# A change to a kernel

A Trainium2 kernel in raw Bass. Each change is traced through the code before it is run; then its result is given, and at the end why.

## The inputs

From the reference program:

~~~python
kernel_name = 'mk_seq_postln_d4_jaxref_r8_9b6edc'
~~~

The reference program's inputs, by name, type and shape:

~~~text
L0_attn_hidden_states: float32 [2, 512, 512]
L0_attn_w_qkv: float32 [768, 512]
L0_attn_b_qkv: float32 [768]
L0_attn_w_dense: float32 [512, 512]
L0_attn_b_dense: float32 [512]
L0_ffn_Wq: float32 [64, 512]
L0_ffn_Wr: float32 [48, 64]
L0_ffn_aux_keys: float32 [128, 64]
L0_ffn_aux_values: float32 [128, 512]
L0_ffn_Wvd: float32 [32, 512]
L0_ffn_Wvu: float32 [512, 32]
L0_ffn_Wu1: float32 [128, 512]
L0_ffn_bu1: float32 [128]
L0_ffn_Wu2: float32 [1, 128]
L0_ffn_bu2: float32 [1]
L0_ffn_gate_w1: float32 []
L0_ffn_gate_bias: float32 []
L0_ffn_log_rel: float32 [128]
L1_attn_Wq: float32 [4096, 512]
L1_attn_Wk: float32 [1024, 512]
L1_attn_Wv: float32 [1024, 512]
L1_attn_Wo: float32 [512, 4096]
L1_ffn_Wg: float32 [1376, 512]
L1_ffn_Wu: float32 [1376, 512]
L1_ffn_Wd: float32 [512, 1376]
L1_ffn_ag: float32 [1376]
L1_ffn_au: float32 [1376]
L1_ffn_ad: float32 [512]
L2_attn_Wq: float32 [512, 512]
L2_attn_bq: float32 [512]
L2_attn_Wk: float32 [512, 512]
L2_attn_bk: float32 [512]
L2_attn_Wv: float32 [512, 512]
L2_attn_bv: float32 [512]
L2_attn_Wo: float32 [512, 512]
L2_attn_bo: float32 [512]
L2_ffn_gate_w: float32 [8, 512]
L2_ffn_base_w: float32 [512, 512]
L2_ffn_base_b: float32 [512]
L2_ffn_lora_A: float32 [8, 16, 512]
L2_ffn_lora_B: float32 [8, 512, 16]
L3_attn_wq: float32 [512, 512]
L3_attn_wk: float32 [512, 128]
L3_attn_wv: float32 [512, 128]
L3_attn_wo: float32 [512, 512]
L3_ffn_w1q: float32 [1376, 128]
L3_ffn_a1: float32 [2, 512]
L3_ffn_b1: float32 [1376, 2]
L3_ffn_w3q: float32 [1376, 128]
L3_ffn_a3: float32 [2, 512]
L3_ffn_b3: float32 [1376, 2]
L3_ffn_w2q: float32 [512, 344]
L3_ffn_a2: float32 [2, 1376]
L3_ffn_b2: float32 [512, 2]
~~~

## The kernel

This version passes the check below. Parts that the changes do not touch are left out, as marked.

~~~python
from contextlib import ExitStack
import numpy as np
import concourse.bass as bass
from concourse import mybir
F32 = mybir.dt.float32
BF16 = mybir.dt.bfloat16
F32R = mybir.dt.float32r
U32 = mybir.dt.uint32
ALU = mybir.AluOpType
ACT = mybir.ActivationFunctionType
AX = mybir.AxisListType
P = 128
NB = 2
T = 512
NT = T // P
D = 512
NC = D // P
EPS = 1e-5
MASKED = -1e30
TAKEN = -3e38
NH, HD = 32, 16
GROUPS = 8
SR = 6 * HD
MR = 3
# ... lines 25 to 32 left out
    def __init__(self, sem, name, per=0):
        self.sem, self.name, self.per, self.total = sem, name, per, 0
    def at(self, n):
        return Signal.batch * self.per + n
# ... lines 37 to 41 left out
    def __init__(self, both):
        self.both = both
# ... lines 44 to 46 left out
    def __init__(self, whole, before):
        self.whole, self.sem, self.before = whole, whole.sem, before
    def at(self, n):
        return self.before + n
class Steps:
    def __init__(self, eng, sig):
        self.eng, self.sig, self.n = eng, sig, 0
    def done(self, ins):
        self.n += 1
        ins.then_inc(self.sig.sem, 1)
        return self.n
    def wait(self, n=None):
        self.eng.wait_ge(self.sig.sem, self.n if n is None else n)
    def link(self, ins):
        self.done(ins)
        self.wait()
def build(nc, d, out):
# ... lines 64 to 68 left out
    def sb(name, shape, dt=F32, where=None):
        return (where or ctx).enter_context(nc.sbuf_tensor(name, shape, dt))
    with ctx:
        PS = ctx.enter_context(nc.psum_tensor("PS", [P, 8, 512], F32))
        XBB = sb("XBB", [P, NB, NT, D])
        XTT = sb("XTT", [P, NB, NC, T])
        XB, XT = PerBatch(XBB), PerBatch(XTT)
        ident_masks = sb("ident_masks", [P, 3, P])
        ident_masks_b = sb("ident_masks_b", [P, 3, P], BF16)
        ident = ident_masks[:, 0]
# ... lines 79 to 81 left out
        ones = sb("ones", [P, P])
        halfneg = sb("halfneg", [P, 1])
        S = sb("S", [P, 2, D])
# ... lines 85 to 88 left out
        LV = sb("LV", [P, NB * NT])
        VST = sb("VST", [P, NB * NT, 6])
        VV = sb("VV", [P, NB * NT, 2])
        iota8 = sb("iota8", [P, 8])
# ... lines 93 to 99 left out
        WC = sb("WC", [P, 4640])
        S_const = sig("const_loaded")
        S_w0, S_w0o, S_w2, S_w3 = sig("w0_loaded"), sig("w0o_loaded"), sig("w2_loaded"), sig("w3_loaded")
        S_f0, S_b2, S_f2, S_f3 = sig("f0_w_loaded"), sig("b2_loaded"), sig("f2_w_loaded"), sig("f3_w_loaded")
# ... lines 104 to 117 left out
            def tensor(self, pe):
                pass
            def scalar(self, act):
                pass
            def vector(self, dve, st):
                pass
            def gpsimd(self, pool):
                pass
        TAIL = "y_ready var_ready rstd_ready x_ready xt_psum_ready xt_ready".split()
# ... lines 127 to 134 stand in the diff
                if not y_tile:
                    n["y_ready"] = 0
                if last:
                    n["xt_psum_ready"] = n["xt_ready"] = 0
                self.s_y, self.s_v, self.s_r, self.s_x, self.s_tp, self.s_t = [
                    s_tail[k].claim(n[k]) for k in TAIL]
            def y_bank(self, t):
                return t if self.banks else t % 2
            def t_bank(self, t):
                return (4 if self.banks else 2) + t % 2
            def turn(self, pe, u, ps):
                pe.wait_ge(self.s_x.sem, self.s_x.at(u + 1))
                for c in range(NC):
                    x = pe.transpose(ps[:, c * P:(c + 1) * P], self.XB[:, u, c * P:(c + 1) * P], ident[:, :])
                x.then_inc(self.s_tp.sem, 1)
            def tensor(self, pe):
                for t in range(NT + 2):
                    if t < NT and self.y:
                        if t >= 2 and not self.banks:
                            pe.wait_ge(self.s_v.sem, self.s_v.at(t - 1))
                        self.y(pe, t, PS[:, self.y_bank(t), :]).then_inc(self.s_y.sem, 1)
                    if t >= 2 and not self.last:
# ... lines 157 to 166 stand in the diff
                    else:
                        dve.wait_ge(self.y_done[0].sem, self.y_done[0].at(self.y_done[1]))
                    if self.biased:
                        dve.wait_ge(self.biased.sem, self.biased.at(NT * self.b + t + 1))
                    if self.mul is not None:
                        st.link(dve.tensor_tensor(src, y, self.mul, ALU.mult))
                        y = src
                    st.link(dve.scalar_tensor_tensor(src, self.XB[:, t, :], self.times, y, ALU.mult, ALU.add))
# ... lines 175 to 180 left out
                dve.tensor_scalar(ve[:, t % 2, :], mv[:, t % 2, 1:2], EPS, None, ALU.add)\
                   .then_inc(self.s_v.sem, 1)
            def finish(self, dve, u):
                dve.wait_ge(self.s_r.sem, self.s_r.at(u + 1))
                src = S[:, u % 2, :] if self.y or self.y_done else self.XB[:, u, :]
                dve.tensor_scalar(self.XB[:, u, :], src, mv[:, u % 2, 0:1], rstd[:, u % 2, :],
                                  ALU.subtract, ALU.mult).then_inc(self.s_x.sem, 1)
            def vector(self, dve, st):
                for t in range(NT + 1):
                    if t < NT:
                        self.mean(dve, st, t, PS[:, self.y_bank(t), :] if self.y else
                                  PS[:, 4 + t, :] if self.y_done else None)
                    if t >= 1:
                        self.finish(dve, t - 1)
# ... lines 195 to 202 stand in the diff
                for t in range(NT):
                    self.root(pool, t)
            def take(self, act, t, ps):
                act.wait_ge(self.s_tp.sem, self.s_tp.at(t + 1))
                act.copy(self.XT[:, :, t * P:(t + 1) * P], ps.rearrange("p (c q) -> p c q", c=NC))\
                   .then_inc(self.s_t.sem, 1)
            def scalar(self, act):
                for t in range(0 if self.last else NT):
                    self.take(act, t, PS[:, self.t_bank(t), :])
# ... lines 212 to 235 left out
        s_lv, s_lvd = sig("variance_ready"), sig("logvar_ready")
        def variances(dve, st, b):
            for t in range(NT):
                st.done(dve.bn_stats(VST[:, NT * b + t, :], XBB[:, b, t, :]))
            st.wait()
            for t in range(NT):
                dve.bn_aggr(VV[:, NT * b + t, :], VST[:, NT * b + t, :]).then_inc(s_lv.sem, 1)
        A16 = ExitStack()
        KQ = sb("KQ", [P, 48, T], BF16, A16)
# ... lines 245 to 268 left out
        class Attention16(Stage):
# ... lines 270 to 297 left out
                self.tails = [Tail(b, self.y_tile, banks=True, biased=self.on["biased"] if bo is not None else None)
                              for b in range(NB)]
# ... lines 300 to 388 left out
                    pe.wait_ge(on["exp_ready"].sem, on["exp_ready"].at(n - 1))
# ... lines 390 to 447 left out
            def y_tile(self, pe, t, ps):
                return self.out_part(pe, 1, t, NC - 1, t)
# ... lines 450 to 542 left out
                pe.wait_ge(on["exp_ready"].sem, on["exp_ready"].at(10 * last))
# ... lines 544 to 687 left out
            def low(self, pool, m):
                on = self.on
                pool.wait_ge(on["mid_ready"].sem, on["mid_ready"].at(m + 1))
                pool.tensor_tensor(LOW[:, m % 3, :], REST[:, m % 2, :], MID[:, m % 3, :], ALU.subtract)\
                    .then_inc(s16["lo_ready"].sem, 1)
# ... lines 693 to 709 left out
                pool.wait_ge(on["exp_ready"].sem, on["exp_ready"].at(n + 1))
# ... lines 711 to 763 left out
                            .then_inc(s16["biased"].sem, 1)
# ... lines 765 to 799 left out
                   .then_inc(s16["exp_ready"].sem, 1)
# ... lines 801 to 872 left out
            def load_rows(self, sp, m):
# ... lines 874 to 883 left out
                rows = s16["rows%d_loaded" % (m % 3)]
# ... lines 885 to 890 left out
            def high_rows(self, eng, m):
# ... lines 892 to 895 left out
                rows = s16["rows%d_loaded" % (m % 3)]
                eng.wait_ge(on["hi_ready"].sem, on["hi_ready"].at(m + 1))
                for r in (0, 1, 2) if kind == "q" else (2, 3, 4):
                    eng.dma_start(KQ[r * HD:(r + 1) * HD, a:a + 8, :], HI[:, m % 3, :]).then_inc(rows.sem, 16)
            def sync(self, sp, prefetch):
                on = self.on
                n = 24 if self.wide else 16
                ones = KQ[SR:SR + MR, self.slots:self.slots + n, :].bitcast(F32)
                sp.dma_start(ones, d["c_ones"][:, 0:n * T // 2]).then_inc(s16["ones_loaded"].sem, 16)
# ... lines 905 to 912 left out
                for G in range(1, NB * GROUPS):
# ... lines 914 to 917 left out
                        self.load_rows(sp, self.late[G - self.lag])
# ... lines 919 to 936 stand in the diff
            av_psum=1, av_ready=1, p_psum=1, p_ready=1, r_psum=1, learned_psum=1, logvar_psum=1,
            masked_ready=1, exp_ready=1, learned=1, gate_arg=1, gate=1, weights_ready=1,
            wT_psum=1, wT_ready=1).items()}
        c0 = WC[:, :]
        f0_Wq = c0[:, 0:256].rearrange("p (c n) -> p c n", c=NC)
        f0_Wu1 = c0[:, 256:768].rearrange("p (c n) -> p c n", c=NC)
# ... lines 943 to 946 left out
        f0_keysT = c0[0:64, 1520:1648]
        f0_WvuT = c0[0:32, 1648:2160]
# ... lines 949 to 1078 stand in the diff
            "exp recip norm pT_psum pT pv oT_hi oT y added").split()}
        s1_tab = sig("l1_tab_loaded")
        s1_xh, s1_xl = sig("l1_x_hi"), sig("l1_x_lo")
# ... lines 1082 to 1087 left out
        class Attention1(Stage):
            b = 0
            def __init__(self):
                self.tails = [Tail(b) for b in range(NB)]
            def project(self, pe, p):
                u, j = divmod(p, 5)
                g, b = divmod(u, NB)
                if b == 0 and j in (0, 2):
                    k = "a" if j == 0 else "b"
                    pe.wait_ge(s1[k + "_hi"].sem, g + 1)
                    pe.wait_ge(s1[k + "_lo"].sem, g + 1)
                if g == 0 and j == 0:
                    pe.wait_ge(s1_xh.sem, NC * (b + 1))
                    pe.wait_ge(s1_xl.sem, NC * (b + 1))
                if p >= 2:
                    pe.wait_ge(s1["read"].sem, p - 1)
                w, n = (A1H, A1L) if j < 2 else (B1H, B1L), (P, 0, 0, P, 2 * P)[j]
                for c in range(NC):
                    pairs = ((w[0], XH[b]), (w[1], XH[b]), (w[0], XL[b]))
                    for i, (a, x) in enumerate(pairs):
                        x = pe.matmul(PS[:, p % 2, :], a[:, c, n:n + P], x[:, c, :],
                                      start=(c == 0 and i == 0), stop=(c == NC - 1 and i == 2))
                    if c == NC - 1:
# ... lines 1111 to 1120 left out
            def scores(self, pe, n, i):
# ... lines 1122 to 1125 left out
                if m >= 2:
                    pe.wait_ge(s1["exp"].sem, m - 1)
# ... lines 1128 to 1236 left out
                dve.wait_ge(s1["exp"].sem, 4 * n + i + 1)
                dve.reciprocal(RCP[:, n % 2, i:i + 1], SM[:, n % 2, i:i + 1]).then_inc(s1["recip"].sem, 1)
            def vector(self, dve, st):
# ... lines 1240 to 1266 left out
                last = self.tails[0]
# ... lines 1268 to 1288 left out
            def high(self, act, g, which):
                if which == "a":
# ... lines 1291 to 1293 left out
                    act.copy(A1H[:, :, :], A1[:, :, 0:256]).then_inc(s1["a_hi"].sem, 1)
                elif which == "b":
# ... lines 1296 to 1298 left out
                    act.copy(B1H[:, :, :], B1).then_inc(s1["b_hi"].sem, 1)
                else:
# ... lines 1301 to 1303 left out
                    act.copy(Wo1H[:, :, :], Wo1).then_inc(s1["wo_hi"].sem, 1)
            def x_high(self, act, b):
                for c in range(NC):
                    act.copy(XH[b][:, c, :], XTT[:, b, c, :]).then_inc(s1_xh.sem, 1)
            def x_low(self, pool, b):
                for c in range(NC):
                    pool.wait_ge(s1_xh.sem, NC * b + c + 1)
                    pool.tensor_tensor(XL[b][:, c, :], XTT[:, b, c, :], XH[b][:, c, :].bitcast(F32), ALU.subtract)\
                        .then_inc(s1_xl.sem, 1)
            def early_scalar(self, act):
                self.x_high(act, 0)
                self.high(act, 0, "a")
                self.high(act, 0, "b")
            def early_gpsimd(self, pool):
                self.x_low(pool, 0)
                self.low(pool, 0, "a")
            def parts(self, n):
                u, h = divmod(n, GQ)
                g, b = divmod(u, NB)
                if (b, h) == (0, 2):
# ... lines 1324 to 1328 left out
            def scalar(self, act):
                self.x_high(act, 1)
                for n in range(GQ * NU):
                    if self.parts(n):
                        self.high(act, *self.parts(n))
                    for i in range(NT):
# ... lines 1335 to 1340 left out
                        act.activation(PR[:, n % 2, at:at + w], PS[:, 2 + i % 2, 0:w],
                                       ACT.Exp, bias=NX[:, n % 2, i:i + 1],
                                       accum_out=SM[:, n % 2, i:i + 1]).then_inc(s1["exp"].sem, 1)
# ... lines 1344 to 1363 left out
            def low(self, pool, g, which):
# ... lines 1365 to 1422 left out
        RING = 4
# ... lines 1424 to 1431 left out
        WH = sb("WH", [P, RING, 1536], F32R, F1)
        WL = sb("WL", [P, RING, 1536], F32R, F1)
# ... lines 1434 to 1443 left out
        class Ffn1(Stage):
            def __init__(self, b):
                self.b, self.tail = b, Tail(b, y_done=(f1["down"], M1), mul=AD[:, :])
# ... lines 1447 to 1477 left out
            def high(self, act, m):
                act.wait_ge(f1[f"w{m % RING}"].sem, f1[f"w{m % RING}"].at(16 * (m // RING + 1)))
                if m >= RING:
                    act.wait_ge(f1["down"].sem, f1["down"].at(m - RING + 1))
                act.copy(WH[:, m % RING, :], f1w[m % RING]).then_inc(f1["w_hi"].sem, 1)
# ... lines 1483 to 1515 left out
            def gpsimd(self, pool):
                for m in range(M1):
                    pool.wait_ge(f1["w_hi"].sem, f1["w_hi"].at(m + 1))
                    w = f1w[m % RING]
                    pool.tensor_tensor(WL[:, m % RING, :], w, WH[:, m % RING, :].bitcast(F32), ALU.subtract)\
                        .then_inc(f1["w_lo"].sem, 1)
                self.tail.gpsimd(pool)
            def load(self, sp, m):
                sp.dma_start(f1w[m % RING], d["f1_w"][m]).then_inc(f1[f"w{m % RING}"].sem, 16)
            def sync(self, sp):
# ... lines 1526 to 1536 left out
                for m in range(RING, M1):
                    sp.wait_ge(f1["w_lo"].sem, f1["w_lo"].at(m - RING + 1))
                    self.load(sp, m)
                    if m in (4, 5, 6, 7) and self.b == 0:
# ... lines 1541 to 1554 stand in the diff
        f2_base = WC[:, 0:2048].rearrange("p (c n) -> p c n", c=NC)
        f2_ga = WC[:, 2048:2592].rearrange("p (c n) -> p c n", c=NC)
# ... lines 1557 to 1623 stand in the diff
        Z = sb("Z", [LR, T], F32R, F3)
# ... lines 1625 to 1640 left out
        class Ffn3(Stage):
            def __init__(self, b):
                self.b, self.tail = b, Tail(b, self.y_tile, last=True)
            def y_tile(self, pe, t, ps):
                for k in range(3):
                    pe.matmul(ps, HS[:, k, t * P:(t + 1) * P], f3_w2[:, k, :], start=(k == 0), stop=False)
                return pe.matmul(ps, Z2[:, t * P:(t + 1) * P], B2[:, :], start=False, stop=True)
# ... lines 1648 to 1712 left out
            def gpsimd(self, pool):
                if self.b == 0:
                    low, up = slice(64, 96), slice(M3 * P, 2 * M3 * P)
                    pool.wait_ge(f3_b_hi.sem, 2)
                    pool.tensor_tensor(BP[low, up], f3_b[low, up], BP[low, up].bitcast(F32), ALU.subtract)\
                        .then_inc(f3_b_lo.sem, 1)
                self.tail.gpsimd(pool)
# ... lines 1720 to 1737 left out
        def bias2(eng):
            eng.wait_ge(S_b2.sem, 16 * 2)
        def load3(eng):
            eng.wait_ge(S_w3.sem, 16 * 3)
        def prefetch0(sp, k):
            if k == 0:
                sp.dma_start(WC[:, 0:2293], d["f0_w"]).then_inc(S_f0.sem, 16)
                sp.wait_ge(a0.on["rest_ready"].sem, a0.on["rest_ready"].at(NB * 5))
                a1.first(sp)
        def prefetch2(sp, k):
# ... lines 1748 to 1751 left out
            else:
                at = slice((0, 2048, 4096)[k - 1], (2048, 4096, 5120)[k - 1])
                sp.dma_start(WA[:, at], d["w3"][:, at]).then_inc(S_w3.sem, 16)
        def prefetch3(sp, k):
            at = slice(1248 * k, 1248 * (k + 1))
            sp.dma_start(WB[:, at], d["f3_w"][:, at]).then_inc(S_f3.sem, 16)
# ... lines 1758 to 1768 stand in the diff
        block = ctx.enter_context(nc.Block())
# ... lines 1770 to 1808 left out
        def _(sp):
            def until(stage):
                sp.wait_ge(S_bar.sem, 4 * (stages.index(stage) + 1))
# ... lines 1812 to 1818 left out
            sp.dma_start(XTT[:, 1], d["xT"][1]).then_inc(S_xT[1].sem, 16)
# ... lines 1820 to 1831 left out
            until(a1)
# ... lines 1833 to 1835 left out
            f1s[1].sync(sp)
# ... lines 1837 to 1843 stand in the diff
            sp.dma_start(A2[:, :, :], d["f3_a2"]).then_inc(f3_a2_loaded.sem, 16)
            for b in range(NB):
                until(f3s[b])
# ... lines 1847 to 1853 left out
def tables():
# ... lines 1855 to 1865 left out
    rows = lambda a, b: np.repeat(np.concatenate([a, b], 1).T, 8, axis=0)
# ... lines 1867 to 1877 left out
    both = np.concatenate([cos, cos], 0)
# ... lines 1879 to 1910 left out
    bc = lambda v: np.tile(v.reshape(1, -1), (P, 1))
# ... lines 1912 to 1980 left out
~~~

## The check

Each version is built for the chip and then run in the instruction-level simulator with its race detector on. The run must end, and the outputs must be finite and agree with the reference within bounds. A version can fail by a data race, a semaphore race, a deadlock, NaN or inf, wrong values, a read of memory that it has not written, or a refusal by the build. The simulator fills memory that was never written with NaN and refuses most reads of bytes that still belong to an earlier tile.

## Change 1, to the kernel above

~~~diff
--- before.py
+++ after.py
@@ -127,8 +127,9 @@
         s_tail = {k: sig("tail_" + k) for k in TAIL}
         class Tail(Stage):
             def __init__(self, b, y_tile=None, y_done=None, mul=None, add=None, times=1.0,
-                         last=False, banks=False, biased=None):
+                         last=False, banks=False, biased=None, after=None):
                 self.times, self.banks, self.b, self.biased = times, banks, b, biased
+                self.before = after
                 self.XB, self.XT = XBB[:, b], XTT[:, b]
                 self.y, self.y_done, self.mul, self.add_t, self.last = y_tile, y_done, mul, add, last
                 n = dict.fromkeys(TAIL, NT)
@@ -157,10 +158,14 @@
                         if t >= 4:
                             pe.wait_ge(self.s_t.sem, self.s_t.at(t - 3))
                         self.turn(pe, t - 2, PS[:, self.t_bank(t), :])
+            def slot_free(self, eng, t):
+                if t >= 2:
+                    eng.wait_ge(self.s_x.sem, self.s_x.at(t - 1))
+                elif self.before:
+                    eng.wait_ge(self.before.s_x.sem, self.before.s_x.at(NT - 1 + t))
             def mean(self, dve, st, t, y):
                 src = S[:, t % 2, :]
-                if t >= 2:
-                    dve.wait_ge(self.s_x.sem, self.s_x.at(t - 1))
+                self.slot_free(dve, t)
                 if y is not None:
                     if self.y:
                         dve.wait_ge(self.s_y.sem, self.s_y.at(t + 1))
@@ -195,8 +200,7 @@
                 dve.wait_ge(self.s_x.sem, self.s_x.at(NT))
             def root(self, pool, t):
                 pool.wait_ge(self.s_v.sem, self.s_v.at(t + 1))
-                if t >= 2:
-                    pool.wait_ge(self.s_x.sem, self.s_x.at(t - 1))
+                self.slot_free(pool, t)
                 pool.tensor_tensor(rstd[:, t % 2, :], ve[:, t % 2, :], halfneg[:, :], ALU.pow)\
                     .then_inc(self.s_r.sem, 1)
             def gpsimd(self, pool):
@@ -919,18 +923,18 @@
                     if G >= 12:
                         prefetch(sp, G - 12)
         F0 = ExitStack()
-        QF = sb("QF", [64, T], F32, F0)
-        GEL = sb("GEL", [P, T], F32, F0)
+        QF = sb("QF", [64, NB, T], F32, F0)
+        GEL = sb("GEL", [P, NB, T], F32, F0)
         RKT = sb("RKT", [48, P], F32, F0)
         G = sb("G", [64, 2 * P], F32, F0)
         AVT = sb("AVT", [32, P], F32, F0)
         PT0 = sb("PT0", [P, D], F32, F0)
-        RS = sb("RS", [P, NT, 2 * P], F32, F0)
-        MRP = sb("MRP", [P, NT, P], F32, F0)
+        RS = sb("RS", [P, NB, NT, 2 * P], F32, F0)
+        MRP = sb("MRP", [P, NB, NT, P], F32, F0)
         M8 = sb("M8", [P, NT, 8], F32, F0)
-        EX = sb("EX", [P, NT, P], F32, F0)
-        W0T = sb("W0T", [P, T], F32, F0)
-        GA = sb("GA", [P, 12, NT], F32, F0)
+        EX = sb("EX", [P, NB, NT, P], F32, F0)
+        W0T = sb("W0T", [P, NB, T], F32, F0)
+        GA = sb("GA", [P, 12, NB * NT], F32, F0)
         F0.close()
         f0 = {k: sig("f0_" + k, n) for k, n in dict(
             q_psum=1, q_ready=1, u_psum=1, gelu_ready=1, rk_psum=1, rk_ready=1, g_psum=1, g_ready=1,
@@ -949,130 +953,173 @@
         f0_lr = c0[:, 2160:2288]
         f0_bu1, f0_Wu2, f0_bu2, f0_gw, f0_gb = [c0[:, 2288 + i:2289 + i] for i in range(5)]
         class Ffn0(Stage):
-            def __init__(self, b):
-                self.b, self.tail = b, Tail(b, self.y_tile, times=2.0)
-            def y_tile(self, pe, t, ps):
-                return pe.matmul(ps, W0T[:, t * P:(t + 1) * P], PT0[:, :], start=True, stop=True)
+            b = 0
+            def __init__(self):
+                one = Tail(0, self.y_tile, times=2.0)
+                self.tails = [one, Tail(1, self.y_tile, times=2.0, after=one)]
+            def y_tile(self, pe, b, t):
+                return pe.matmul(self.y_bank(b, t), W0T[:, b, t * P:(t + 1) * P], PT0[:, :], start=True, stop=True)
+            def y_bank(self, b, t):
+                return PS[:, (4, 0)[b] + t % 2, :]
+            def x_bank(self, b, t):
+                return PS[:, (6, 2)[b] + t % 2, :]
+            def routes(self, b):
+                return PS[:, 4:6, :] if b == 0 else PS[:, 0:2, :]
             def tensor(self, pe):
                 pe.wait_ge(S_f0.sem, 16)
                 def mms(ps, pairs, s):
                     for i, (a, b) in enumerate(pairs):
                         x = pe.matmul(ps, a, b, start=(i == 0), stop=(i == len(pairs) - 1))
                     x.then_inc(f0[s].sem, 1)
-                mms(PS[0:64, 0, :], [(f0_Wq[:, c, :], XT[:, c, :]) for c in range(NC)], "q_psum")
-                mms(PS[:, 1, :], [(f0_Wu1[:, c, :], XT[:, c, :]) for c in range(NC)], "u_psum")
                 mms(PS[0:48, 2, 0:P], [(f0_WrT, f0_keysT)], "rk_psum")
                 mms(PS[0:32, 3, 0:P], [(f0_Wvd[:, c, :], f0_avT[:, c, :]) for c in range(NC)], "av_psum")
-                pe.wait_ge(f0["rk_ready"].sem, f0["rk_ready"].at(1))
+                mms(PS[0:64, 0, :], [(f0_Wq[:, c, :], XTT[:, 0, c, :]) for c in range(NC)], "q_psum")
+                pe.wait_ge(f0["rk_ready"].sem, 1)
                 mms(PS[0:64, 2, 0:P], [(f0_Wr, RKT[:, :])], "g_psum")
-                pe.wait_ge(f0["av_ready"].sem, f0["av_ready"].at(1))
+                pe.wait_ge(f0["av_ready"].sem, 1)
                 mms(PS[:, 3, :], [(AVT[:, :], f0_WvuT)], "p_psum")
-                pe.wait_ge(f0["g_ready"].sem, f0["g_ready"].at(1))
-                pe.wait_ge(f0["q_ready"].sem, f0["q_ready"].at(1))
+                for b in range(NB):
+                    if b:
+                        mms(PS[0:64, 6, :], [(f0_Wq[:, c, :], XTT[:, 1, c, :]) for c in range(NC)], "q_psum")
+                    mms(PS[:, 7 if b else 1, :], [(f0_Wu1[:, c, :], XTT[:, b, c, :]) for c in range(NC)], "u_psum")
+                    pe.wait_ge(f0["g_ready"].sem, 1)
+                    pe.wait_ge(f0["q_ready"].sem, b + 1)
+                    if b:
+                        pe.wait_ge(f0["gelu_ready"].sem, 1)
+                    for t in range(NT):
+                        x = pe.matmul(self.routes(b)[:, t // 2, 256 * (t % 2):256 * (t % 2) + 256],
+                                      QF[:, b, t * P:(t + 1) * P], G[:, :], start=True, stop=True)
+                    x.then_inc(f0["r_psum"].sem, 1)
+                for b in range(NB):
+                    pe.wait_ge(f0["gelu_ready"].sem, b + 1)
+                    for t in range(NT):
+                        x = pe.matmul(PS[:, 2, P + 4 * b + t:P + 4 * b + t + 1], GEL[:, b, t * P:(t + 1) * P], f0_Wu2,
+                                      start=True, stop=True)
+                x.then_inc(f0["learned_psum"].sem, 1)
+                pe.wait_ge(s_lvd.sem, 1)
+                mms(PS[:, 2, 256:256 + NB * NT], [(ones[:, :], LV[:, :])], "logvar_psum")
+                self.turn_weights(pe, 0)
+                pe.wait_ge(f0["wT_ready"].sem, 1)
+                for n in range(NB * NT + 2):
+                    if n < NB * NT:
+                        b, t = divmod(n, NT)
+                        if n == NT:
+                            pe.wait_ge(f0["wT_ready"].sem, 2)
+                        if t >= 2:
+                            pe.wait_ge(self.tails[b].s_v.sem, self.tails[b].s_v.at(t - 1))
+                        self.y_tile(pe, b, t).then_inc(self.tails[b].s_y.sem, 1)
+                    if n == 1:
+                        self.turn_weights(pe, 1)
+                    if n >= 2:
+                        b, t = divmod(n - 2, NT)
+                        if t >= 2:
+                            pe.wait_ge(self.tails[b].s_t.sem, self.tails[b].s_t.at(t - 1))
+                        self.tails[b].turn(pe, t, self.x_bank(b, t))
+            def turn_weights(self, pe, b):
+                pe.wait_ge(f0["weights_ready"].sem, b + 1)
+                if b:
+                    pe.wait_ge(f0["wT_ready"].sem, 1)
+                else:
+                    pe.wait_ge(f0["p_ready"].sem, 1)
                 for t in range(NT):
-                    x = pe.matmul(PS[:, 4 + t // 2, 256 * (t % 2):256 * (t % 2) + 256],
-                                  QF[:, t * P:(t + 1) * P], G[:, :], start=True, stop=True)
-                x.then_inc(f0["r_psum"].sem, 1)
-                pe.wait_ge(f0["gelu_ready"].sem, f0["gelu_ready"].at(1))
-                for t in range(NT):
-                    x = pe.matmul(PS[:, 6, t:t + 1], GEL[:, t * P:(t + 1) * P], f0_Wu2,
-                                  start=True, stop=True)
-                x.then_inc(f0["learned_psum"].sem, 1)
-                if self.b == 0:
-                    pe.wait_ge(s_lvd.sem, 1)
-                    mms(PS[:, 7, 0:NB * NT], [(ones[:, :], LV[:, :])], "logvar_psum")
-                pe.wait_ge(f0["weights_ready"].sem, f0["weights_ready"].at(1))
-                for t in range(NT):
-                    x = pe.transpose(PS[:, 4, t * P:(t + 1) * P], EX[:, t, :], ident[:, :])
+                    x = pe.transpose(PS[:, 3, t * P:(t + 1) * P], EX[:, b, t, :], ident[:, :])
                 x.then_inc(f0["wT_psum"].sem, 1)
-                pe.wait_ge(f0["wT_ready"].sem, f0["wT_ready"].at(1))
-                pe.wait_ge(f0["p_ready"].sem, f0["p_ready"].at(1))
-                self.tail.tensor(pe)
             def scalar(self, act):
-                act.wait_ge(f0["u_psum"].sem, f0["u_psum"].at(1))
-                act.activation(GEL[:, :], PS[:, 1, :], ACT.Gelu_apprx_tanh, bias=f0_bu1)\
-                   .then_inc(f0["gelu_ready"].sem, 1)
-                if self.b == 0:
-                    act.wait_ge(s_lv.sem, NB * NT)
-                    act.activation(LV[:, :], VV[:, :, 1], ACT.Ln, bias=1.0).then_inc(s_lvd.sem, 1)
-                else:
-                    a1.early_scalar(act)
-                act.wait_ge(f0["masked_ready"].sem, f0["masked_ready"].at(1))
-                act.activation(EX[:, :, :], MRP[:, :, :], ACT.Exp).then_inc(f0["exp_ready"].sem, 1)
-                act.wait_ge(f0["learned_psum"].sem, f0["learned_psum"].at(1))
-                act.activation(GA[:, 3, :], PS[:, 6, 0:NT], ACT.Sigmoid, bias=f0_bu2)\
+                act.wait_ge(s_lv.sem, NB * NT)
+                act.activation(LV[:, :], VV[:, :, 1], ACT.Ln, bias=1.0).then_inc(s_lvd.sem, 1)
+                for b in range(NB):
+                    act.wait_ge(f0["u_psum"].sem, b + 1)
+                    act.activation(GEL[:, b, :], PS[:, 7 if b else 1, :], ACT.Gelu_apprx_tanh, bias=f0_bu1)\
+                       .then_inc(f0["gelu_ready"].sem, 1)
+                for b in range(NB):
+                    act.wait_ge(f0["masked_ready"].sem, b + 1)
+                    act.activation(EX[:, b], MRP[:, b], ACT.Exp).then_inc(f0["exp_ready"].sem, 1)
+                    if b == 0:
+                        a1.early_scalar(act)
+                act.wait_ge(f0["learned_psum"].sem, 1)
+                act.activation(GA[:, 3, :], PS[:, 2, P:P + NB * NT], ACT.Sigmoid, bias=f0_bu2)\
                    .then_inc(f0["learned"].sem, 1)
-                act.wait_ge(f0["gate_arg"].sem, f0["gate_arg"].at(1))
+                act.wait_ge(f0["gate_arg"].sem, 1)
                 act.activation(GA[:, 7, :], GA[:, 5, :], ACT.Sigmoid).then_inc(f0["gate"].sem, 1)
-                act.wait_ge(f0["wT_psum"].sem, f0["wT_psum"].at(1))
-                act.copy(W0T[:, :], PS[:, 4, :]).then_inc(f0["wT_ready"].sem, 1)
-                self.tail.scalar(act)
+                for b in range(NB):
+                    act.wait_ge(f0["wT_psum"].sem, b + 1)
+                    act.copy(W0T[:, b, :], PS[:, 3, :]).then_inc(f0["wT_ready"].sem, 1)
+                for b in range(NB):
+                    for t in range(NT):
+                        self.tails[b].take(act, t, self.x_bank(b, t))
             def gpsimd(self, pool):
-                if self.b == NB - 1:
-                    a1.early_gpsimd(pool)
-                self.tail.gpsimd(pool)
-            def vector(self, dve, st):
-                dve.wait_ge(S_f0.sem, 16)
-                dve.wait_ge(f0["rk_psum"].sem, f0["rk_psum"].at(1))
-                dve.tensor_copy(RKT[:, :], PS[0:48, 2, 0:P]).then_inc(f0["rk_ready"].sem, 1)
-                dve.wait_ge(f0["av_psum"].sem, f0["av_psum"].at(1))
-                dve.tensor_copy(AVT[:, :], PS[0:32, 3, 0:P]).then_inc(f0["av_ready"].sem, 1)
-                dve.wait_ge(f0["q_psum"].sem, f0["q_psum"].at(1))
-                dve.tensor_copy(QF[:, :], PS[0:64, 0, :]).then_inc(f0["q_ready"].sem, 1)
-                dve.wait_ge(f0["g_psum"].sem, f0["g_psum"].at(1))
-                st.done(dve.tensor_scalar(G[:, 0:P], PS[0:64, 2, 0:P], 1.0 / np.sqrt(48.0), None, ALU.mult))
-                dve.tensor_scalar(G[:, P:2 * P], f0_keysT, 0.125, None, ALU.mult)\
-                   .then_inc(f0["g_ready"].sem, 1)
-                dve.wait_ge(f0["p_psum"].sem, f0["p_psum"].at(1))
-                dve.tensor_copy(PT0[:, :], PS[:, 3, :]).then_inc(f0["p_ready"].sem, 1)
-                if self.b == 0:
-                    variances(dve, st, NB - 1)
-                dve.wait_ge(f0["r_psum"].sem, f0["r_psum"].at(1))
-                rps = PS[:, 4:6, :].rearrange("p a (s h n) -> p (a s) h n", s=2, h=2)
-                rs = RS[:, :, :].rearrange("p t (h n) -> p t h n", h=2)
+                a1.early_gpsimd(pool)
+                for b in range(NB):
+                    self.tails[b].gpsimd(pool)
+            def choose(self, dve, st, b):
+                dve.wait_ge(f0["r_psum"].sem, b + 1)
+                rps = self.routes(b).rearrange("p a (s h n) -> p (a s) h n", s=2, h=2)
+                rs = RS[:, b].rearrange("p t (h n) -> p t h n", h=2)
                 for h in range(2):
                     st.done(dve.tensor_tensor(rs[:, :, h, :], rps[:, :, h, :],
                                               f0_lr.unsqueeze(1).to_broadcast([P, NT, P]), ALU.add))
                 st.wait()
                 for t in range(NT):
-                    st.done(dve.max(M8[:, t, :], RS[:, t, 0:P]))
+                    st.done(dve.max(M8[:, t, :], RS[:, b, t, 0:P]))
                 st.wait()
                 for t in range(NT):
-                    st.done(dve.match_replace(MRP[:, t, :], M8[:, t, :], RS[:, t, 0:P], TAKEN))
+                    st.done(dve.match_replace(MRP[:, b, t, :], M8[:, t, :], RS[:, b, t, 0:P], TAKEN))
                 st.wait()
-                st.link(dve.tensor_scalar(MRP[:, :, :], MRP[:, :, :], TAKEN, 1.0, ALU.is_equal, ALU.subtract))
-                st.link(dve.scalar_tensor_tensor(MRP[:, :, :], MRP[:, :, :], -MASKED, RS[:, :, P:2 * P],
-                                                 ALU.mult, ALU.add))
-                st.link(dve.tensor_reduce(GA[:, 10, :], MRP[:, :, :], AX.X, ALU.max))
-                dve.tensor_tensor(MRP[:, :, :], MRP[:, :, :],
-                                  GA[:, 10, :].unsqueeze(2).to_broadcast([P, NT, P]), ALU.subtract)\
+                mrp, top = MRP[:, b], GA[:, 10, b * NT:(b + 1) * NT]
+                st.link(dve.tensor_scalar(mrp, mrp, TAKEN, 1.0, ALU.is_equal, ALU.subtract))
+                st.link(dve.scalar_tensor_tensor(mrp, mrp, -MASKED, RS[:, b, :, P:2 * P], ALU.mult, ALU.add))
+                st.link(dve.tensor_reduce(top, mrp, AX.X, ALU.max))
+                dve.tensor_tensor(mrp, mrp, top.unsqueeze(2).to_broadcast([P, NT, P]), ALU.subtract)\
                    .then_inc(f0["masked_ready"].sem, 1)
-                if self.b == 0:
-                    dve.wait_ge(f0["logvar_psum"].sem, f0["logvar_psum"].at(1))
-                    st.link(dve.tensor_reduce(GA[:, 8, 0:1], PS[:, 7, 0:NB * NT], AX.X, ALU.add))
-                    st.link(dve.tensor_scalar(GA[:, 8, 1:2], GA[:, 8, 0:1], 1.0 / (NB * T), 1e-6,
-                                              ALU.mult, ALU.add))
-                    st.link(dve.reciprocal(GA[:, 8, 2:3], GA[:, 8, 1:2]))
-                st.link(dve.tensor_scalar(GA[:, 9, :], LV[:, self.b * NT:(self.b + 1) * NT], GA[:, 8, 2:3], 0.5,
-                                          ALU.mult, ALU.mult))
-                dve.wait_ge(f0["learned"].sem, f0["learned"].at(1))
+            def vector(self, dve, st):
+                variances(dve, st, NB - 1)
+                dve.wait_ge(S_f0.sem, 16)
+                dve.wait_ge(f0["rk_psum"].sem, 1)
+                dve.tensor_copy(RKT[:, :], PS[0:48, 2, 0:P]).then_inc(f0["rk_ready"].sem, 1)
+                dve.wait_ge(f0["av_psum"].sem, 1)
+                dve.tensor_copy(AVT[:, :], PS[0:32, 3, 0:P]).then_inc(f0["av_ready"].sem, 1)
+                dve.wait_ge(f0["q_psum"].sem, 1)
+                dve.tensor_copy(QF[:, 0, :], PS[0:64, 0, :]).then_inc(f0["q_ready"].sem, 1)
+                dve.wait_ge(f0["g_psum"].sem, 1)
+                st.done(dve.tensor_scalar(G[:, 0:P], PS[0:64, 2, 0:P], 1.0 / np.sqrt(48.0), None, ALU.mult))
+                dve.tensor_scalar(G[:, P:2 * P], f0_keysT, 0.125, None, ALU.mult)\
+                   .then_inc(f0["g_ready"].sem, 1)
+                dve.wait_ge(f0["p_psum"].sem, 1)
+                dve.tensor_copy(PT0[:, :], PS[:, 3, :]).then_inc(f0["p_ready"].sem, 1)
+                self.choose(dve, st, 0)
+                dve.wait_ge(f0["q_psum"].sem, 2)
+                dve.tensor_copy(QF[:, 1, :], PS[0:64, 6, :]).then_inc(f0["q_ready"].sem, 1)
+                self.choose(dve, st, 1)
+                dve.wait_ge(f0["logvar_psum"].sem, 1)
+                st.link(dve.tensor_reduce(GA[:, 8, 0:1], PS[:, 2, 256:256 + NB * NT], AX.X, ALU.add))
+                st.link(dve.tensor_scalar(GA[:, 8, 1:2], GA[:, 8, 0:1], 1.0 / (NB * T), 1e-6, ALU.mult, ALU.add))
+                st.link(dve.reciprocal(GA[:, 8, 2:3], GA[:, 8, 1:2]))
+                st.link(dve.tensor_scalar(GA[:, 9, :], LV[:, :], GA[:, 8, 2:3], 0.5, ALU.mult, ALU.mult))
+                dve.wait_ge(f0["learned"].sem, 1)
                 st.link(dve.scalar_tensor_tensor(GA[:, 4, :], GA[:, 3, :], 2.5, GA[:, 9, :], ALU.mult, ALU.add))
                 st.link(dve.tensor_scalar(GA[:, 4, :], GA[:, 4, :], 0.0, 5.0, ALU.max, ALU.min))
                 st.link(dve.tensor_scalar(GA[:, 4, :], GA[:, 4, :], 0.5, 1.0 / 1.5, ALU.subtract, ALU.mult))
                 st.link(dve.tensor_scalar(GA[:, 4, :], GA[:, 4, :], 0.0, 1.0, ALU.max, ALU.min))
                 dve.tensor_scalar(GA[:, 5, :], GA[:, 4, :], f0_gw, f0_gb, ALU.mult, ALU.add)\
                    .then_inc(f0["gate_arg"].sem, 1)
-                dve.wait_ge(f0["gate"].sem, f0["gate"].at(1))
+                dve.wait_ge(f0["exp_ready"].sem, NB)
+                st.done(dve.tensor_reduce(GA[:, 2, :], EX[:, :, :, :].rearrange("p b t n -> p (b t) n"), AX.X, ALU.add))
+                dve.wait_ge(f0["gate"].sem, 1)
                 st.link(dve.tensor_scalar(GA[:, 11, :], GA[:, 7, :], 0.05, None, ALU.is_ge))
-                st.link(dve.tensor_tensor(GA[:, 7, :], GA[:, 7, :], GA[:, 11, :], ALU.mult))
-                dve.wait_ge(f0["exp_ready"].sem, f0["exp_ready"].at(1))
-                st.link(dve.tensor_reduce(GA[:, 2, :], EX[:, :, :], AX.X, ALU.add))
+                st.done(dve.tensor_tensor(GA[:, 7, :], GA[:, 7, :], GA[:, 11, :], ALU.mult))
                 st.link(dve.reciprocal(GA[:, 2, :], GA[:, 2, :]))
                 st.link(dve.tensor_tensor(GA[:, 2, :], GA[:, 2, :], GA[:, 7, :], ALU.mult))
-                dve.tensor_tensor(EX[:, :, :], EX[:, :, :],
-                                  GA[:, 2, :].unsqueeze(2).to_broadcast([P, NT, P]), ALU.mult)\
-                   .then_inc(f0["weights_ready"].sem, 1)
-                self.tail.vector(dve, st)
+                for b in range(NB):
+                    w = GA[:, 2, b * NT:(b + 1) * NT]
+                    dve.tensor_tensor(EX[:, b], EX[:, b], w.unsqueeze(2).to_broadcast([P, NT, P]), ALU.mult)\
+                       .then_inc(f0["weights_ready"].sem, 1)
+                for n in range(NB * NT + 1):
+                    if n < NB * NT:
+                        b, t = divmod(n, NT)
+                        self.tails[b].mean(dve, st, t, self.y_bank(b, t))
+                    if n:
+                        self.tails[(n - 1) // NT].finish(dve, (n - 1) % NT)
+                dve.wait_ge(self.tails[1].s_x.sem, self.tails[1].s_x.at(NT))
         NG, NU = 8, 16
         s1 = {k: sig("l1_" + k) for k in (
             "a_loaded b_loaded wo_loaded a_hi a_lo b_hi b_lo wo_hi wo_lo proj read rope v_psum v_ready scores negmax "
@@ -1541,14 +1588,14 @@
                         at = slice((m - 4) * 2048, (m - 3) * 2048)
                         sp.dma_start(WA[:, at], d["w2"][:, at]).then_inc(S_w2.sem, 16)
         F2 = ExitStack()
-        LO = sb("LO", [P, NT, P], F32, F2)
-        LG = sb("LG", [P, NT, 8], F32, F2)
-        M82 = sb("M82", [P, NT, 8], F32, F2)
-        I8 = sb("I8", [P, NT, 8], U32, F2)
-        IF = sb("IF", [P, NT, 2], F32, F2)
-        WF = sb("WF", [P, 2, NT, 8], F32, F2)
-        GW = sb("GW", [P, 4, NT], F32, F2)
-        LT = sb("LT", [P, T], F32, F2)
+        LO = sb("LO", [P, NB, NT, P], F32, F2)
+        LG = sb("LG", [P, NB * NT, 8], F32, F2)
+        M82 = sb("M82", [P, NB * NT, 8], F32, F2)
+        I8 = sb("I8", [P, NB * NT, 8], U32, F2)
+        IF = sb("IF", [P, NB * NT, 2], F32, F2)
+        WF = sb("WF", [P, 2, NB * NT, 8], F32, F2)
+        GW = sb("GW", [P, 4, NB * NT], F32, F2)
+        LT = sb("LT", [P, NB, T], F32, F2)
         F2.close()
         f2 = {k: sig("f2_" + k, n) for k, n in dict(
             low_psum=1, diff=1, exp=1, low_ready=1, lT_psum=1, lT_ready=1).items()}
@@ -1557,67 +1604,100 @@
         f2_B = WC[:, 2592:3104]
         f2_b = WC[:, 3104:3616]
         class Ffn2(Stage):
-            def __init__(self, b):
-                self.b, self.tail = b, Tail(b, self.y_tile, add=f2_b)
-            def y_tile(self, pe, t, ps):
+            b = 0
+            def __init__(self):
+                one = Tail(0, self.low_part, add=f2_b)
+                self.tails = [one, Tail(1, self.low_part, add=f2_b, after=one)]
+            def base_part(self, pe, b, t):
                 for c in range(NC):
-                    pe.matmul(ps, XT[:, c, t * P:(t + 1) * P], f2_base[:, c, :], start=(c == 0), stop=False)
-                return pe.matmul(ps, LT[:, t * P:(t + 1) * P], f2_B, start=False, stop=True)
-            def low(self, t):
-                return PS[:, 4 + t // 2, 256 * (t % 2):256 * (t % 2) + 136]
+                    pe.matmul(PS[:, t, :], XTT[:, b, c, t * P:(t + 1) * P], f2_base[:, c, :], start=(c == 0), stop=False)
+            def low_part(self, pe, b, t):
+                return pe.matmul(PS[:, t, :], LT[:, b, t * P:(t + 1) * P], f2_B, start=False, stop=True)
+            def low(self):
+                return PS[:, 4:8, :].rearrange("p a (s n) -> p (a s) n", s=2)
+            def x_bank(self, t):
+                return PS[:, 5 + 2 * (t % 2), :]
             def tensor(self, pe):
                 pe.wait_ge(S_f2.sem, 16)
+                for b in range(NB):
+                    for t in range(NT):
+                        for c in range(NC):
+                            x = pe.matmul(self.low()[:, NT * b + t, 0:136], XTT[:, b, c, t * P:(t + 1) * P],
+                                          f2_ga[:, c, :], start=(c == 0), stop=(c == NC - 1))
+                x.then_inc(f2["low_psum"].sem, 1)
                 for t in range(NT):
-                    for c in range(NC):
-                        x = pe.matmul(self.low(t), XT[:, c, t * P:(t + 1) * P], f2_ga[:, c, :],
-                                      start=(c == 0), stop=(c == NC - 1))
-                x.then_inc(f2["low_psum"].sem, 1)
-                pe.wait_ge(f2["low_ready"].sem, f2["low_ready"].at(1))
+                    self.base_part(pe, 0, t)
+                for b in range(NB):
+                    pe.wait_ge(f2["low_ready"].sem, b + 1)
+                    for t in range(NT):
+                        x = pe.transpose(PS[:, 4 + 2 * b, t * P:(t + 1) * P], LO[:, b, t, :], ident[:, :])
+                    x.then_inc(f2["lT_psum"].sem, 1)
+                one, two = self.tails
+                pe.wait_ge(f2["lT_ready"].sem, 1)
                 for t in range(NT):
-                    x = pe.transpose(PS[:, 6, t * P:(t + 1) * P], LO[:, t, :], ident[:, :])
-                x.then_inc(f2["lT_psum"].sem, 1)
-                pe.wait_ge(f2["lT_ready"].sem, f2["lT_ready"].at(1))
-                self.tail.tensor(pe)
+                    self.low_part(pe, 0, t).then_inc(one.s_y.sem, 1)
+                pe.wait_ge(f2["lT_ready"].sem, 2)
+                for t in range(NT):
+                    pe.wait_ge(one.s_v.sem, one.s_v.at(t + 1))
+                    self.base_part(pe, 1, t)
+                    self.low_part(pe, 1, t).then_inc(two.s_y.sem, 1)
+                    if t >= 2:
+                        pe.wait_ge(one.s_t.sem, one.s_t.at(t - 1))
+                    one.turn(pe, t, self.x_bank(t))
+                for t in range(NT):
+                    pe.wait_ge(*((two.s_t.sem, two.s_t.at(t - 1)) if t >= 2 else (one.s_t.sem, one.s_t.at(t + 3))))
+                    two.turn(pe, t, self.x_bank(t))
             def scalar(self, act):
-                act.wait_ge(f2["diff"].sem, f2["diff"].at(1))
+                act.wait_ge(f2["diff"].sem, 1)
                 act.activation(GW[:, 1, :], GW[:, 0, :], ACT.Exp).then_inc(f2["exp"].sem, 1)
-                act.wait_ge(f2["lT_psum"].sem, f2["lT_psum"].at(1))
-                act.copy(LT[:, :], PS[:, 6, :]).then_inc(f2["lT_ready"].sem, 1)
-                self.tail.scalar(act)
+                for b in range(NB):
+                    act.wait_ge(f2["lT_psum"].sem, b + 1)
+                    act.copy(LT[:, b, :], PS[:, 4 + 2 * b, :]).then_inc(f2["lT_ready"].sem, 1)
+                for tail in self.tails:
+                    for t in range(NT):
+                        tail.take(act, t, self.x_bank(t))
             def gpsimd(self, pool):
-                self.tail.gpsimd(pool)
+                for tail in self.tails:
+                    tail.gpsimd(pool)
             def vector(self, dve, st):
+                N = NB * NT
                 dve.wait_ge(S_f2.sem, 16)
-                dve.wait_ge(f2["low_psum"].sem, f2["low_psum"].at(1))
-                for t in range(NT):
-                    st.done(dve.tensor_copy(LG[:, t, :], self.low(t)[:, P:P + 8]))
+                dve.wait_ge(f2["low_psum"].sem, 1)
+                st.link(dve.tensor_copy(LG[:, :, :], self.low()[:, :, P:P + 8]))
+                for n in range(N):
+                    st.done(dve.max(M82[:, n, :], LG[:, n, :]))
                 st.wait()
-                for t in range(NT):
-                    st.done(dve.max(M82[:, t, :], LG[:, t, :]))
-                st.wait()
-                for t in range(NT):
-                    st.done(dve.max_index(I8[:, t, :], M82[:, t, :], LG[:, t, :]))
                 dve.tensor_tensor(GW[:, 0, :], M82[:, :, 1], M82[:, :, 0], ALU.subtract)\
                    .then_inc(f2["diff"].sem, 1)
+                for n in range(N):
+                    st.done(dve.max_index(I8[:, n, :], M82[:, n, :], LG[:, n, :]))
                 st.wait()
-                st.done(dve.tensor_copy(IF[:, :, :], I8[:, :, 0:2]))
-                dve.wait_ge(f2["exp"].sem, f2["exp"].at(1))
+                st.link(dve.tensor_copy(IF[:, :, :], I8[:, :, 0:2]))
+                bc = lambda a: a.unsqueeze(2).to_broadcast([P, N, 8])
+                for k in range(2):
+                    st.done(dve.tensor_tensor(WF[:, k, :, :], iota8[:, :].unsqueeze(1).to_broadcast([P, N, 8]),
+                                              bc(IF[:, :, k]), ALU.is_equal))
+                dve.wait_ge(f2["exp"].sem, 1)
                 st.link(dve.tensor_scalar(GW[:, 2, :], GW[:, 1, :], 1.0, None, ALU.add))
                 st.link(dve.reciprocal(GW[:, 2, :], GW[:, 2, :]))
                 st.link(dve.tensor_scalar(GW[:, 2, :], GW[:, 2, :], 2.0, None, ALU.mult))
                 st.link(dve.tensor_tensor(GW[:, 3, :], GW[:, 2, :], GW[:, 1, :], ALU.mult))
-                bc = lambda a: a.unsqueeze(2).to_broadcast([P, NT, 8])
                 for k in range(2):
-                    st.link(dve.tensor_tensor(WF[:, k, :, :], iota8[:, :].unsqueeze(1).to_broadcast([P, NT, 8]),
-                                              bc(IF[:, :, k]), ALU.is_equal))
-                    st.link(dve.tensor_tensor(WF[:, k, :, :], WF[:, k, :, :], bc(GW[:, 2 + k, :]), ALU.mult))
+                    st.done(dve.tensor_tensor(WF[:, k, :, :], WF[:, k, :, :], bc(GW[:, 2 + k, :]), ALU.mult))
+                st.wait()
                 st.link(dve.tensor_tensor(WF[:, 0, :, :], WF[:, 0, :, :], WF[:, 1, :, :], ALU.add))
-                for t in range(NT):
-                    x = dve.tensor_tensor(LO[:, t, :].rearrange("p (e r) -> p e r", e=8),
-                                          self.low(t)[:, 0:P].rearrange("p (e r) -> p e r", e=8),
-                                          WF[:, 0, t, :].unsqueeze(2).to_broadcast([P, 8, 16]), ALU.mult)
-                x.then_inc(f2["low_ready"].sem, 1)
-                self.tail.vector(dve, st)
+                for b in range(NB):
+                    rows = slice(b * NT, (b + 1) * NT)
+                    dve.tensor_tensor(LO[:, b].rearrange("p t (e r) -> p t e r", e=8),
+                                      self.low()[:, rows, 0:P].rearrange("p t (e r) -> p t e r", e=8),
+                                      WF[:, 0, rows, :].unsqueeze(3).to_broadcast([P, NT, 8, 16]), ALU.mult)\
+                       .then_inc(f2["low_ready"].sem, 1)
+                for n in range(N + 1):
+                    if n < N:
+                        self.tails[n // NT].mean(dve, st, n % NT, PS[:, n % NT, :])
+                    if n:
+                        self.tails[(n - 1) // NT].finish(dve, (n - 1) % NT)
+                dve.wait_ge(self.tails[1].s_x.sem, self.tails[1].s_x.at(NT))
         F3 = ExitStack()
         XS = sb("XS", [P, T], F32, F3)
         LR = 96
@@ -1758,11 +1838,11 @@
             if k == 3:
                 sp.dma_start(f3_b, d["f3_b"]).then_inc(S_f3.sem, 16)
         a0 = Attention16(W0, Wo0, 8, 1.0 / 16, load0, bcols[:, 0:5], b0v, True, bo0, bias_loaded=bias0)
-        f0s = [Ffn0(b) for b in range(NB)]
+        f0s = [Ffn0()]
         a1 = Attention1()
         f1s = [Ffn1(b) for b in range(NB)]
         a2 = Attention16(W2, Wo2, 32, 0.25, load2, bcols[:, 5:13], b2v, False, bo2, bias_loaded=bias2)
-        f2s = [Ffn2(b) for b in range(NB)]
+        f2s = [Ffn2()]
         a3 = Attention16(W3, Wo3, 8, 0.25, load3)
         f3s = [Ffn3(b) for b in range(NB)]
         stages = [a0, *f0s, a1, *f1s, a2, *f2s, a3, *f3s]
@@ -1837,7 +1917,7 @@
             Signal.batch = 0
             until(f1s[1])
             a2.sync(sp, prefetch2)
-            until(f2s[1])
+            until(f2s[-1])
             a3.sync(sp, prefetch3)
             until(a3)
             sp.dma_start(B2[:, :], d["f3_b2"]).then_inc(f3_a2_loaded.sem, 16)
~~~

### Trace

1. Hunks in order.
 - Tail gains `after`, stored as `self.before`.
 - `slot_free` replaces the `t >= 2` waits in `mean` (DVE) and `root` (Pool). It guards the two slots of S, mv, ve and rstd.
 - F0 buffers QF, GEL, RS, MRP, EX, W0T and GA double.
 - Ffn0 becomes one stage over both batches. It uses banks 0..7, the f0 semaphores and the tail signals, and it places `a1.early_scalar` and `a1.early_gpsimd` anew.
 - F2 buffers double.
 - Ffn2 becomes one stage: low results in banks 4..7, y in banks 0..3, x transposes in banks 5 and 7.
 - The lists `f0s` and `f2s` have one member each, and sync uses `until(f2s[-1])`.

2. `slot_free`. For the second tail, t=0 waits `before.s_x.at(3)`, which is finish(2), the last user of slot 0. t=1 waits `at(4)`, which is finish(3), slot 1. In the DVE loop, n=4 calls mean(1,0) after finish(2) was issued at n=3. n=5 calls mean(1,1) after finish(3) was issued at n=4. Neither wait can be stuck on a later DVE instruction. Pool's root(1,0) waits for the same count 3 before overwriting rstd slot 0. ve slot 0 is rewritten only after finish(2), which itself waited `s_r`. This closes.

3. Tail counts. `claim` gives each tail its base, and `at` returns `self.before + n` on that share, independent of `Signal.batch`. Tail 0 is claimed before tail 1. PE increments s_y and s_tp in batch order, DVE s_v and s_x, Pool s_r, ACT s_t. The counts match.

4. Ffn0 start. DVE runs `variances` first, so ACT's `s_lv` wait is met and Ln increments s_lvd. PE writes rk to bank 2, av to bank 3 and q to bank 0. G overwrites bank 2 after rk_ready, and P overwrites bank 3 after av_ready. u for batch 0 is bank 1, and routes(0) are banks 4 and 5. Batch 1's q is bank 6 and its u is bank 7. routes(1) are banks 0 and 1, after `q_ready` 2 (so QF batch 0 was copied) and `gelu_ready` 1 (bank 1 read). No cycle: DVE's choose(0) needs only r_psum 1.

5. Bank 2 afterwards. Learned results lie in columns 128..135, logvar in 256..263. PE increments learned_psum and, s_lvd being met, issues the logvar matmul. ACT reads `PS[:, 2, P:P + NB * NT]` after learned_psum 1. Does anything order that read after the logvar write? ACT's other waits, such as masked_ready 1 and 2, which come from r_psum, need no PE work issued after learned. Nothing does. The bytes are disjoint, but the Trainium skill's PSUM page says two engines on one bank and quadrant collide whatever the columns. DVE's logvar read beside ACT's learned read has the same shape. In likely timing the tiny matmul is long finished, since ACT first runs two Exps and the early copies. This is a possible bank conflict, not a certain one.

6. Weights and y. turn_weights(0) writes bank 3 after p_ready 1. turn_weights(1), at n=1, writes it after `wT_ready` 1, so ACT has copied the first. y(0) uses banks 4 and 5, read by choose(0) before weights_ready. y(1) at n=4 uses bank 0, read by choose(1) earlier. x(0) uses banks 6 and 7, whose q and u were read. x(1,0) at n=6 uses bank 2: logvar and learned were read before weights_ready. x(1,1) at n=7 uses bank 3 after wT_ready 2. DVE emits both weights_ready increments before any mean, so PE's wait at n=1 is met. This closes.

7. DVE scalars in Ffn0. The reduce into GA[:, 2] is `done`, and the later `link` on GA[:, 11] waits for the cumulative count. The reciprocal's link covers the product in GA[:, 7]. M8 is rewritten in choose(1) after the `st.wait()` that followed match_replace. This closes.

8. The early calls. The removed text ran `a1.early_scalar(act)` only under `self.b == 0 ... else`, that is, in the second Ffn0 stage. Batch 0's stage had then finished and its `take` had written XTT[:, 0]. The new text runs it after the Exp of b=0:
`if b == 0: a1.early_scalar(act)`.
early_scalar, not touched by the diff, starts with `self.x_high(act, 0)`, which does `act.copy(XH[b][:, c, :], XTT[:, b, c, :])`. Which contents does XTT[:, 0] hold there? The writer of the new x^T is `self.tails[b].take(act, t, ...)`, at the end of the same `scalar`, on the same engine queue. All four takes of batch 0 follow the copy. So XH[0] receives the a0 output, not the Ffn0 output, on every schedule.

9. Could the low half repair it? `x_low` on Pool computes XTT[:, 0] - XH[0] after s1_xh, and it stands ahead of the first root. The takes need s_tp, from s_x, from s_r, which Pool's root increments behind x_low. So x_low also reads the old x^T, and XH + XL equals the old x.

10. Is XH[0] written again? `Attention1.scalar` begins with `self.x_high(act, 1)`, batch 1 only, and that copy is after the barrier and fresh. The PE in `project` waits `s1_xh` at NC * (b + 1) = 4 for b=0, already met, and multiplies XH[0] and XL[0]. No printed line refreshes them. Attention 1 for batch 0 therefore projects q and k from the input of Ffn0.

11. Size of the error. The tail forms LN(2x + y). If y is small against an already normalised x, old and new x are close. y is a sum of routed rows with a gate, so the difference should be well above rounding; the split hi/lo products suggest a narrow bound. The values stay finite.

12. Aliasing. F0 grows by about 14.5 KB per partition, and XH and A1H are written during it. The allocations of XH and A1H are left out, so an overlap cannot be settled.

13. Ffn2. Eight low groups fill banks 4..7, two per bank; each group ends before the next starts, so clearing the bits loses no data. base_part(0) opens banks 0..3 and low_part closes each. The LO multiply for b=0 reads banks 4 and 5, then PE transposes into 4 while DVE reads 6 and 7. The second transpose uses bank 6 after low_ready 2. x banks 5 and 7 are free once lT_ready is 2. base_part(1,t) follows `one.s_v.at(t + 1)`, so y(0,t) was read. two.turn waits `one.s_t.at(3)` and `at(4)` for t=0 and 1. The writes to XTT[:, 1] follow every base_part(1). The 4-D LO pattern has three free dims. This closes.

14. Sync. `until(f2s[-1])` names the merged stage. The `until(a0)` line is left out.

15. Weighing. The stale XH[0]/XL[0] copy is certain on every schedule and gives finite, differing numbers. The bank 2 overlap of step 5 is possible only if it is judged by order rather than by time. The forecast is wrong values.

Verdict before the run: it gives wrong values (chance of passing: 7 in 100).

### Result

The version failed with a data race.

~~~text
PsumBankConflict: PSUM bank conflict (core 0): Activation READ(PS) and the earlier PE WRITE(PS) both use PSUM bank 2, partitions 0-31, and nothing orders them: the earlier instruction is PE instruction #1312 and engine Activation is only synchronized with PE instructions through #1311.
Prior Instruction I-1857 :  PE Matmult wait:S[logvar_ready]>=1 out=[dt.float32@PS_set+1280:[[4096, 128], [1, 8]]] in=[dt.float32@LV_set:[[8, 128], [1, 8]], dt.float32@ones_set:[[128, 128], [1, 128]]] start_tensor_calc=True stop_tensor_calc=True tile_size=(128, 128) tile_position=(0, 0)  update:S[f0_logvar_psum]++1
Current Instruction I-12047 : ACT Activation wait:S[f0_learned_psum]>=1 out=[dt.float32@GA_set+24:[[96, 128], [1, 8]]] in=[dt.float32@PS_set+1152:[[4096, 128], [1, 8]], dt.float32@WC_set+2290:[[4640, 128], [1, 1]], 1, 0] func=ActivationFunctionType.Sigmoid  update:S[f0_learned]++1
~~~

## Trying a fix

Step 5: I-12047, ACT's Sigmoid, waits only `learned_psum` while PE's logvar matmul #1312 writes bank 2. ACT must wait `logvar_psum`; DVE's logvar read must wait `learned`. Steps 8 and 9 stand as a hidden fault: the early copies must follow batch 0's takes, on Pool after tail 0.

~~~diff
--- before.py
+++ after.py
@@ -1035,7 +1035,6 @@
                     act.wait_ge(f0["masked_ready"].sem, b + 1)
                     act.activation(EX[:, b], MRP[:, b], ACT.Exp).then_inc(f0["exp_ready"].sem, 1)
-                    if b == 0:
-                        a1.early_scalar(act)
                 act.wait_ge(f0["learned_psum"].sem, 1)
+                act.wait_ge(f0["logvar_psum"].sem, 1)
                 act.activation(GA[:, 3, :], PS[:, 2, P:P + NB * NT], ACT.Sigmoid, bias=f0_bu2)\
                    .then_inc(f0["learned"].sem, 1)
@@ -1048,8 +1047,11 @@
                     for t in range(NT):
                         self.tails[b].take(act, t, self.x_bank(b, t))
+                    if b == 0:
+                        act.wait_ge(self.tails[0].s_t.sem, self.tails[0].s_t.at(NT))
+                        a1.early_scalar(act)
             def gpsimd(self, pool):
+                self.tails[0].gpsimd(pool)
                 a1.early_gpsimd(pool)
-                for b in range(NB):
-                    self.tails[b].gpsimd(pool)
+                self.tails[1].gpsimd(pool)
             def choose(self, dve, st, b):
                 dve.wait_ge(f0["r_psum"].sem, b + 1)
@@ -1092,9 +1094,9 @@
                 self.choose(dve, st, 1)
                 dve.wait_ge(f0["logvar_psum"].sem, 1)
+                dve.wait_ge(f0["learned"].sem, 1)
                 st.link(dve.tensor_reduce(GA[:, 8, 0:1], PS[:, 2, 256:256 + NB * NT], AX.X, ALU.add))
                 st.link(dve.tensor_scalar(GA[:, 8, 1:2], GA[:, 8, 0:1], 1.0 / (NB * T), 1e-6, ALU.mult, ALU.add))
                 st.link(dve.reciprocal(GA[:, 8, 2:3], GA[:, 8, 1:2]))
                 st.link(dve.tensor_scalar(GA[:, 9, :], LV[:, :], GA[:, 8, 2:3], 0.5, ALU.mult, ALU.mult))
-                dve.wait_ge(f0["learned"].sem, 1)
                 st.link(dve.scalar_tensor_tensor(GA[:, 4, :], GA[:, 3, :], 2.5, GA[:, 9, :], ALU.mult, ALU.add))
                 st.link(dve.tensor_scalar(GA[:, 4, :], GA[:, 4, :], 0.0, 5.0, ALU.max, ALU.min))
~~~

Bank 2 is now used in the order PE, ACT, DVE, and the early copies read batch 0's new x^T. The last take of batch 0 needs no root of batch 1, so moving Pool's early work between the tails adds no cycle. Risks remain: the placement of XH and A1H beside the larger F0 buffers, left-out waits in the early calls, and something hidden in Ffn2. They look smaller than the chance of a clean run. Chance of passing: 80 in 100.

The patched version passed the check.

The run confirms that the patched version passes; it was not run on a chip. The two bank 2 waits and the moved early copies ran together, so neither is proven alone. The patch cures the fault, but the Sigmoid now waits for the logvar matmul, and `high` for "a" and "b", which read no x^T, lose their place before batch 0's takes. Moving the learned columns to bank 6, free after `q_ready` 2, would avoid the sharing.

## Why change 1 failed

Two engines that touch one PSUM bank in the same quadrant need an order between them, even where their columns are disjoint; the Trainium skill's PSUM page gives that rule. Before the change, learned stood in `PS[:, 6, t:t + 1]` and logvar in `PS[:, 7, 0:NB * NT]`, so the same missing order did no harm.

On a chip nothing forbids the overlap, and an overlap in time raises PSUM_COLLISION and can spoil the read. In likely timing ACT reads later, so harm is possible on some schedules, not certain (not run).

The trace in hindsight. Step 5 found the exact pair, then discounted it: "a possible bank conflict, not a certain one". Step 15 ranked it below the stale copy by asking whether the overlap would happen in time. The race detector asks for an order, and the check fails on a race; the missing wait was already proven in step 5, and the conflict is met inside Ffn0, before attention 1 computes wrong values.

Step 5 also says DVE's logvar read beside ACT's learned read "has the same shape". DVE waits `logvar_psum` 1, ACT waits `learned_psum` 1, and in change 1 DVE waits `learned` only afterwards, so that pair is indeed unordered too. No run names it; the patched version closes it with the earlier `learned` wait.

The second fault, the early `x_high` of steps 8 to 10, follows from the printed queues, but its effect was not run: the first run stopped at the bank conflict, and the patched version no longer has the early copy. Step 9's order holds.

To carry over. When results are packed into one PSUM bank, check every pair of accesses by two different engines that share a quadrant of that bank, disjoint columns and two reads included. Count a missing order as a fault, whatever the likely timing.
